# First full version of the four-stage hybrid layer: hand-synchronised attention, then chunked FFN, tanh scan and second FFN pipelined over five engines

A Trainium2 kernel in raw Bass, reviewed for correctness before it was run.

## The reference

~~~python
import numpy as np
import jax
import jax.numpy as jnp
def _softmax(x, axis=-1):
    return jax.nn.softmax(x, axis=axis)
def _gelu(x):
    return jax.nn.gelu(x, approximate=True)
def _silu(x):
    return jax.nn.silu(x)
def _sigmoid(x):
    return jax.nn.sigmoid(x)
def _layernorm(x, axis=-1, eps=1e-05):
    m = jnp.mean(x, axis=axis, keepdims=True)
    v = jnp.var(x, axis=axis, keepdims=True)
    return (x - m) / jnp.sqrt(v + eps)
def _scatter_add(tgt, idx, src, axis=0):
    return tgt.at[idx].add(src)
def _segment_sum(src, seg, n):
    return jax.ops.segment_sum(src, seg, n)
kernel_name = 'mk_hybrid_d1_jaxref_r8_48d409'
def setup_inputs(seed: int=0):
    np.random.seed(seed)
    _w = jnp.asarray
    def _L0_attn_a_setup():
        import jax, jax.numpy as jnp
        import numpy as np
        GAMMA = 0.9
        SCALE_BASE = 512.0
        def _xpos(x, downscale=False):
            B, L, D = x.shape
            half = D // 2
            scale_vec = (jnp.arange(0, D, 2, dtype=jnp.float32) + 0.4 * D) / (1.4 * D)
            power = jnp.arange(L, dtype=jnp.float32) / SCALE_BASE
            scale = scale_vec[None, :] ** power[:, None]
            if downscale:
                scale = 1.0 / scale
            inv_freq = 1.0 / 10000.0 ** (jnp.arange(half, dtype=jnp.float32) / half)
            sinusoid = jnp.arange(L, dtype=jnp.float32)[:, None] * inv_freq[None, :]
            sin = jnp.repeat(jnp.sin(sinusoid) * scale, 2, axis=-1)
            cos = jnp.repeat(jnp.cos(sinusoid) * scale, 2, axis=-1)
            x_even = x[..., 0::2]
            x_odd = x[..., 1::2]
            rot = jnp.stack((-x_odd, x_even), axis=-1).reshape(x.shape)
            return x * cos + rot * sin
        def _get_D(seq_len):
            n = jnp.arange(seq_len, dtype=jnp.float32)[:, None]
            m = jnp.arange(seq_len, dtype=jnp.float32)[None, :]
            D = GAMMA ** jnp.abs(n - m)
            return D
        key = jax.random.key(seed)
        k1, k2, k3, k4 = jax.random.split(key, 4)
        B, L, H, Dh = (8, 256, 128, 128)
        X = jax.random.normal(k1, (B, L, H), dtype=jnp.float32)
        W_Q = jax.random.normal(k2, (H, Dh), dtype=jnp.float32) / H
        W_K = jax.random.normal(k3, (H, Dh), dtype=jnp.float32) / H
        W_V = jax.random.normal(k4, (H, Dh), dtype=jnp.float32) / H
        return {'X': X, 'W_Q': W_Q, 'W_K': W_K, 'W_V': W_V}
    _L0_attn_a_in = _L0_attn_a_setup()
    def _L0_attn_b_setup():
        import jax, jax.numpy as jnp
        import numpy as np
        DIM = 128
        STATE = 32
        B, S = (4, 512)
        key = jax.random.key(seed)
        ks = jax.random.split(key, 8)
        sc_b = 1.0 / np.sqrt(DIM)
        sc_c = 1.0 / np.sqrt(STATE)
        return {'x': jax.random.normal(ks[0], (B, S, DIM), dtype=jnp.float32), 'A': jax.random.normal(ks[1], (STATE,), dtype=jnp.float32) * 0.02, 'B_w': jax.random.uniform(ks[2], (STATE, DIM), minval=-sc_b, maxval=sc_b), 'B_b': jax.random.uniform(ks[3], (STATE,), minval=-sc_b, maxval=sc_b), 'C_w': jax.random.uniform(ks[4], (DIM, STATE), minval=-sc_c, maxval=sc_c), 'C_b': jax.random.uniform(ks[5], (DIM,), minval=-sc_c, maxval=sc_c), 'D_w': jax.random.uniform(ks[6], (DIM, DIM), minval=-sc_b, maxval=sc_b), 'D_b': jax.random.uniform(ks[7], (DIM,), minval=-sc_b, maxval=sc_b)}
    _L0_attn_b_in = _L0_attn_b_setup()
    def _L0_ffn_setup():
        import jax, jax.numpy as jnp
        import numpy as np
        B, S, D = (4, 64, 128)
        E, K, H = (64, 8, 32)
        ES, HS = (2, 256)
        key = jax.random.key(seed)
        ks = jax.random.split(key, 8)
        scale = 0.02
        rn = lambda k, shape, s: jax.random.normal(k, shape, jnp.float32) * s
        return {'x': rn(ks[0], (B, S, D), 1.0), 'router_w': rn(ks[1], (D, E), scale), 'router_b': jnp.zeros((E,), jnp.float32), 'w1': rn(ks[2], (E, D, H), scale), 'b1': jnp.zeros((E, H), jnp.float32), 'w2': rn(ks[3], (E, H, D), scale), 'b2': jnp.zeros((E, D), jnp.float32), 'sw1': rn(ks[4], (ES, D, HS), scale), 'sb1': jnp.zeros((ES, HS), jnp.float32), 'sw2': rn(ks[5], (ES, HS, D), scale), 'sb2': jnp.zeros((ES, D), jnp.float32)}
    _L0_ffn_in = _L0_ffn_setup()
    _d = {'L0_attn_a_X': _L0_attn_a_in['X'], 'L0_attn_a_W_Q': _L0_attn_a_in['W_Q'], 'L0_attn_a_W_K': _L0_attn_a_in['W_K'], 'L0_attn_a_W_V': _L0_attn_a_in['W_V'], 'L0_attn_b_A': _L0_attn_b_in['A'], 'L0_attn_b_B_w': _L0_attn_b_in['B_w'], 'L0_attn_b_B_b': _L0_attn_b_in['B_b'], 'L0_attn_b_C_w': _L0_attn_b_in['C_w'], 'L0_attn_b_C_b': _L0_attn_b_in['C_b'], 'L0_attn_b_D_w': _L0_attn_b_in['D_w'], 'L0_attn_b_D_b': _L0_attn_b_in['D_b'], 'L0_ffn_router_w': _L0_ffn_in['router_w'], 'L0_ffn_router_b': _L0_ffn_in['router_b'], 'L0_ffn_w1': _L0_ffn_in['w1'], 'L0_ffn_b1': _L0_ffn_in['b1'], 'L0_ffn_w2': _L0_ffn_in['w2'], 'L0_ffn_b2': _L0_ffn_in['b2'], 'L0_ffn_sw1': _L0_ffn_in['sw1'], 'L0_ffn_sb1': _L0_ffn_in['sb1'], 'L0_ffn_sw2': _L0_ffn_in['sw2'], 'L0_ffn_sb2': _L0_ffn_in['sb2']}
    _x0 = _d['L0_attn_a_X']
    _d['L0_attn_a_X'] = jax.random.normal(jax.random.fold_in(jax.random.key(seed), 1), (8, 512, 128), dtype=_x0.dtype)
    del _x0
    return _d
def reference(L0_attn_a_X, L0_attn_a_W_Q, L0_attn_a_W_K, L0_attn_a_W_V, L0_attn_b_A, L0_attn_b_B_w, L0_attn_b_B_b, L0_attn_b_C_w, L0_attn_b_C_b, L0_attn_b_D_w, L0_attn_b_D_b, L0_ffn_router_w, L0_ffn_router_b, L0_ffn_w1, L0_ffn_b1, L0_ffn_w2, L0_ffn_b2, L0_ffn_sw1, L0_ffn_sb1, L0_ffn_sw2, L0_ffn_sb2):
    def _L0_attn_a_ref(X, W_Q, W_K, W_V):
        import jax, jax.numpy as jnp
        import numpy as np
        GAMMA = 0.9
        SCALE_BASE = 512.0
        def _xpos(x, downscale=False):
            B, L, D = x.shape
            half = D // 2
            scale_vec = (jnp.arange(0, D, 2, dtype=jnp.float32) + 0.4 * D) / (1.4 * D)
            power = jnp.arange(L, dtype=jnp.float32) / SCALE_BASE
            scale = scale_vec[None, :] ** power[:, None]
            if downscale:
                scale = 1.0 / scale
            inv_freq = 1.0 / 10000.0 ** (jnp.arange(half, dtype=jnp.float32) / half)
            sinusoid = jnp.arange(L, dtype=jnp.float32)[:, None] * inv_freq[None, :]
            sin = jnp.repeat(jnp.sin(sinusoid) * scale, 2, axis=-1)
            cos = jnp.repeat(jnp.cos(sinusoid) * scale, 2, axis=-1)
            x_even = x[..., 0::2]
            x_odd = x[..., 1::2]
            rot = jnp.stack((-x_odd, x_even), axis=-1).reshape(x.shape)
            return x * cos + rot * sin
        def _get_D(seq_len):
            n = jnp.arange(seq_len, dtype=jnp.float32)[:, None]
            m = jnp.arange(seq_len, dtype=jnp.float32)[None, :]
            D = GAMMA ** jnp.abs(n - m)
            return D
        B, L, H = X.shape
        D = _get_D(L)
        Q = _xpos(X @ W_Q)
        K = _xpos(X @ W_K, downscale=True)
        V = X @ W_V
        scores = jnp.einsum('bqd,bkd->bqk', Q, K)
        p_attn = jax.nn.softmax(scores, axis=-1)
        p_attn = p_attn * D[None, :, :]
        return jnp.einsum('bqk,bkv->bqv', p_attn, V)
    def _L0_attn_b_ref(x, A, B_w, B_b, C_w, C_b, D_w, D_b):
        import jax, jax.numpy as jnp
        import numpy as np
        DIM = 128
        STATE = 32
        B, S = (4, 512)
        Bu = jnp.einsum('bsd,nd->bsn', x, B_w) + B_b
        Du = jnp.einsum('bsd,ed->bse', x, D_w) + D_b
        Aexp = jnp.exp(A)[None, :]
        state0 = jnp.zeros((x.shape[0], A.shape[0]), dtype=x.dtype)
        def step(state, bu_t):
            state = jnp.tanh(state * Aexp + bu_t)
            return (state, state)
        _, states = jax.lax.scan(step, state0, jnp.swapaxes(Bu, 0, 1))
        states = jnp.swapaxes(states, 0, 1)
        y = jnp.einsum('bsn,en->bse', states, C_w) + C_b + Du
        return y
    def _L0_ffn_ref(x, router_w, router_b, w1, b1, w2, b2, sw1, sb1, sw2, sb2):
        import jax, jax.numpy as jnp
        import numpy as np
        B, S, D = (4, 64, 128)
        E, K, H = (64, 8, 32)
        ES, HS = (2, 256)
        b_, s_, d_ = x.shape
        xf = x.reshape(-1, d_)
        probs = jax.nn.softmax(xf @ router_w + router_b, axis=-1)
        tw, ti = jax.lax.top_k(probs, K)
        tw = tw / jnp.sum(tw, axis=-1, keepdims=True)
        def body(acc, p):
            W1, B1, W2, B2, e = p
            h = jax.nn.silu(xf @ W1 + B1) @ W2 + B2
            cw = jnp.sum(jnp.where(ti == e, tw, 0.0), axis=-1)
            return (acc + cw[:, None] * h, None)
        routed, _ = jax.lax.scan(body, jnp.zeros_like(xf), (w1, b1, w2, b2, jnp.arange(w1.shape[0])))
        def shared_mlp(W1, B1, W2, B2):
            return jax.nn.silu(xf @ W1 + B1) @ W2 + B2
        shared = jnp.sum(jax.vmap(shared_mlp)(sw1, sb1, sw2, sb2), axis=0)
        return (routed + shared).reshape(b_, s_, d_)
    x = L0_attn_a_X
    x = x + _L0_attn_a_ref(_layernorm(x, axis=-1), L0_attn_a_W_Q, L0_attn_a_W_K, L0_attn_a_W_V)
    x = x + _L0_ffn_ref(_layernorm(x, axis=-1), L0_ffn_router_w, L0_ffn_router_b, L0_ffn_w1, L0_ffn_b1, L0_ffn_w2, L0_ffn_b2, L0_ffn_sw1, L0_ffn_sb1, L0_ffn_sw2, L0_ffn_sb2)
    x = x + _L0_attn_b_ref(_layernorm(x, axis=-1), L0_attn_b_A, L0_attn_b_B_w, L0_attn_b_B_b, L0_attn_b_C_w, L0_attn_b_C_b, L0_attn_b_D_w, L0_attn_b_D_b)
    x = x + _L0_ffn_ref(_layernorm(x, axis=-1), L0_ffn_router_w, L0_ffn_router_b, L0_ffn_w1, L0_ffn_b1, L0_ffn_w2, L0_ffn_b2, L0_ffn_sw1, L0_ffn_sb1, L0_ffn_sw2, L0_ffn_sb2)
    return x
_drawn_inputs = setup_inputs
def setup_inputs(seed=0):
    import zlib
    import numpy as np
    out = dict(_drawn_inputs(seed))
    spreads = {'L0_ffn_router_b': (0.0, 0.1),
     'L0_ffn_b1': (0.0, 0.8),
     'L0_ffn_b2': (0.0, 0.1),
     'L0_ffn_sb1': (0.0, 0.1),
     'L0_ffn_sb2': (0.0, 0.1)}
    factors = {'L0_attn_a_W_Q': 8.0,
     'L0_attn_a_W_K': 8.0,
     'L0_attn_a_W_V': 8.0,
     'L0_attn_b_A': 6.345,
     'L0_ffn_w1': 7.891,
     'L0_ffn_w2': 7.116}
    for name, (base, spread) in spreads.items():
        noise = np.random.default_rng([zlib.crc32(name.encode()), seed]).standard_normal(out[name].shape)
        drawn = base * np.exp(spread * noise) if base else spread * noise
        out[name] = jnp.asarray(drawn.astype(out[name].dtype))
    for name, factor in factors.items():
        out[name] = (out[name] * factor).astype(out[name].dtype)
    return out
~~~

## The kernel

A first version; none has passed the check yet.

The kernel runs xPos attention with a post-softmax decay for eight batches. It then streams eight 64-token chunks through MoE FFN, tanh state scan and the same MoE FFN again. Closed-form counters (`fills`, `norms`, `job`) give many of the semaphore targets of the streamed part, for Python integers at the ends and for a loop register in the steady state. The FFN's first products use hi/lo float32r splits in three matmuls to stay near fp32. The scan's tiny steps are interleaved between FFN slots on ScalarE and VectorE.

~~~python
from contextlib import ExitStack
import numpy as np
import concourse.bass as bass
from concourse import mybir
F32 = mybir.dt.float32
F32R = mybir.dt.float32r
ALU = mybir.AluOpType
ACT = mybir.ActivationFunctionType
AX_X = mybir.AxisListType.X
P = 128
NB, L, D = 8, 512, 128
NE, HE = 64, 32
TC = 64
NC = L // TC
G = NB // 2
NS = 4
NR = NE * HE // P
NH = NS + NR
STATE = 32
LAG = 2
NSB = 4
EPS = 1e-5
GAMMA = 0.9
SCALE_BASE = 512.0
STEPS_PER_SLOT = 2
LOWEST = -3.0e38
SIDE = {
    "finish2": (3, NC + 2, 1, 0),
    "prepare2": (2, NC + 1, 2, 1),
    "finish1": (0, NC - 1, 1, 0),
    "prepare1": (-1, NC - 2, 3, 1),
    "scan_out": (1, NC, 0, 1),
    "scan_in": (0, NC - 1, 1, 2),
}
STEADY = (3, NC - 1)
def has(task, c):
    return not isinstance(c, int) or SIDE[task][0] <= c <= SIDE[task][1]
def before(task, c):
    lo, hi = SIDE[task][:2]
    return max(0, min(c - lo, hi - lo + 1)) if isinstance(c, int) else c - lo
def fills(bank, task, c):
    total = 0
    for name, row in SIDE.items():
        if row[2 + bank]:
            total = total + before(name, c) * row[2 + bank]
    for name, row in SIDE.items():
        if name == task:
            break
        if has(name, c):
            total = total + row[2 + bank]
    return total
def norms(task, c):
    order = ("prepare2", "prepare1", "scan_in")
    total = NB
    for name in order:
        total = total + before(name, c)
    for name in order[:order.index(task)]:
        if has(name, c):
            total = total + 1
    return total
def job(second, c):
    if not isinstance(c, int):
        return 2 * c - 2 + second
    first_before = max(0, min(c, NC))
    second_before = max(0, min(c - 2, NC))
    return first_before + second_before + (1 if second and 0 <= c < NC else 0)
def program(nc, X, Wqk, Wv, ropes, Dtab, ident, W1, W2, B1, B2, SB2, RW, RB, Sel, Acol, BwT, Bb, Ck,
            CD, DwT, out):
    ctx = ExitStack()
    with ctx:
        def sb(name, shape, dt=F32):
            return ctx.enter_context(nc.sbuf_tensor(name, shape, dt))
        def sem(name):
            return ctx.enter_context(nc.semaphore(name))
        ps = [ctx.enter_context(nc.psum_tensor(f"bank{i}", [P, 512], F32)) for i in range(8)]
        scores_ps, pT_ps, heads_ps = ps[0:2], ps[2:4], ps[4]
        proj_ps, side_ps = [ps[5], ps[7]], ps[6]
        hid_ps, gate_ps, y_ps, side = ps[0:2], ps[2:4], ps[4:6], ps[6:8]
        wqk = sb("wqk", [P, 4, D])
        wv = sb("wv", [P, D])
        rope = sb("rope", [P, 4, L])
        dtab = sb("dtab", [P, 4, L])
        idn = sb("idn", [P, P])
        w1raw = sb("w1raw", [P, NH * P])
        w1h = sb("w1h", [P, NH * P], F32R)
        w1l = sb("w1l", [P, NH * P], F32R)
        w2 = sb("w2", [P, NH, D])
        b1 = sb("b1", [P, NH])
        b2raw = sb("b2raw", [P, D])
        b2h = sb("b2h", [P, D], F32R)
        b2l = sb("b2l", [P, D], F32R)
        sb2 = sb("sb2", [P, 2])
        sb2sum = sb("sb2sum", [P, 1])
        rw = sb("rw", [P, NE])
        rb = sb("rb", [P, NE])
        selraw = sb("selraw", [P, NR * P])
        sel = sb("sel", [P, NR * P], F32R)
        acol = sb("acol", [P, 1])
        aexp = sb("aexp", [P, 1])
        bwT = sb("bwT", [P, STATE])
        bb = sb("bb", [P, 1])
        ck = sb("ck", [P, G, D])
        cd = sb("cd", [2, D])
        ones2 = sb("ones2", [2, P])
        dwT = sb("dwT", [P, D])
        mhalf = sb("mhalf", [P, 4])
        stats = sb("stats", [P, 4, 6])
        mv = sb("mv", [P, 4, 2])
        veps = sb("veps", [P, 4])
        rstd = sb("rstd", [P, 4])
        xn = sb("xn", [P, 4, D])
        xT = sb("xT", [P, 512])
        xin = sb("xin", [P, 4, D])
        rot = sb("rot", [P, 4, L])
        qT = sb("qT", [P, L])
        kT = sb("kT", [P, L])
        v = sb("v", [P, 4, D])
        nmax = sb("nmax", [P, 4])
        rsum = sb("rsum", [P, 4])
        rinv = sb("rinv", [P, 4])
        p = sb("p", [P, 2, L])
        pd = sb("pd", [P, 4, L])
        heads = sb("heads", [P, NB, L])
        xres = sb("xres", [P, G, D])
        headc = sb("headc", [P, NB, TC])
        x1 = sb("x1", [P, G, D])
        x2 = sb("x2", [P, G, D])
        x2d = sb("x2d", [P, G, D])
        x3 = sb("x3", [P, G, D])
        x3keep = sb("x3keep", [P, G, D])
        fin = sb("fin", [P, G, D])
        xh = [sb(f"xh{i}", [P, 512], F32R) for i in range(2)]
        xl = [sb(f"xl{i}", [P, 512], F32R) for i in range(2)]
        gateT = [sb(f"gateT{i}", [P, 512], F32R) for i in range(2)]
        lg = sb("lg", [P, 2, G, NE])
        top = sb("top", [P, G, 8])
        ex = sb("ex", [P, 2, G, NE])
        gsum = sb("gsum", [P, G])
        ginv = sb("ginv", [P, G])
        gate = sb("gate", [P, G, NE])
        gate2 = sb("gate2", [P, G, 2, NE])
        hid = sb("hid", [P, NSB, 512])
        yT = sb("yT", [P, 512])
        bu = sb("bu", [P, 2, TC])
        st = sb("st", [P, 2, TC])
        u = sb("u", [P, 2])
        w_attn = sem("w_attn")
        w_ffn = sem("w_ffn")
        consts_ready = sem("consts_ready")
        split_hi = sem("split_hi")
        split_done = sem("split_done")
        aexp_ready = sem("aexp_ready")
        x_in = sem("x_in")
        ln_step = sem("ln_step")
        rstd_ready = sem("rstd_ready")
        lnT_ps = sem("lnT_ps")
        xT_ready = sem("xT_ready")
        proj_done = sem("proj_done")
        rot_step = sem("rot_step")
        qk_ready = sem("qk_ready")
        v_ps = sem("v_ps")
        v_ready = sem("v_ready")
        scores_done = sem("scores_done")
        max_ready = sem("max_ready")
        exp_ready = sem("exp_ready")
        norm_step = sem("norm_step")
        pT_done = sem("pT_done")
        pd_ready = sem("pd_ready")
        av_done = sem("av_done")
        heads_ready = sem("heads_ready")
        xres_in = sem("xres_in")
        headc_ready = sem("headc_ready")
        filled = [sem("side0_filled"), sem("side1_filled")]
        emptied = [sem("side0_emptied"), sem("side1_emptied")]
        keep_ready = sem("keep_ready")
        xh_ready = sem("xh_ready")
        xl_ready = sem("xl_ready")
        route_step = sem("route_step")
        gexp_ready = sem("gexp_ready")
        hid_done = sem("hid_done")
        gateb_done = sem("gateb_done")
        silu_ready = sem("silu_ready")
        gated_ready = sem("gated_ready")
        used = sem("used")
        y_done = sem("y_done")
        yT_ready = sem("yT_ready")
        u_ready = sem("u_ready")
        st_ready = sem("st_ready")
        st_zero = sem("st_zero")
        stored = sem("stored")
        ROUTE = 9
        attn_loads = [(wqk[:], Wqk), (wv[:], Wv), (rope[:], ropes), (idn[:], ident), (dtab[:], Dtab)]
        ffn_loads = [(w1raw[:], W1), (w2[:], W2), (b1[:], B1), (b2raw[:], B2), (sb2[:], SB2), (rw[:], RW),
                     (rb[:], RB), (selraw[:], Sel), (acol[:], Acol), (bwT[:], BwT), (bb[:], Bb),
                     (ck[:], Ck), (cd[:], CD), (dwT[:], DwT)]
        ALL_ATTN, ALL_FFN = 16 * len(attn_loads), 16 * len(ffn_loads)
        x_by_batch = X.rearrange("b (k p) d -> b p k d", p=P)
        x_by_chunk = X.rearrange("(k g) (c t) d -> c g t k d", g=2, t=TC)
        out_by_chunk = out.rearrange("(k g) (c t) d -> c g t k d", g=2, t=TC)
        def iterations(eng, body):
            for c in range(-1, STEADY[0]):
                body(c)
            with eng.Fori(*STEADY) as c:
                body(c)
            for c in range(STEADY[1], NC + 3):
                body(c)
        FINISH = 2
        PREP = 3
        SCAN_OUT = 13
        SCAN_IN = 14
        def first_slot(c):
            return (0 <= c < NC) if isinstance(c, int) else True
        def second_slot(c):
            return (2 <= c < NC + 2) if isinstance(c, int) else True
        def scans(c):
            return (1 <= c <= NC) if isinstance(c, int) else True
        def slots(c, main, step, stages):
            for half in (0, 1):
                real = (first_slot, second_slot)[half](c)
                for j in range(NH):
                    at = half * NH + j
                    t = at * STEPS_PER_SLOT
                    if scans(c) and t < TC and step:
                        step(c, t)
                    if real and main:
                        main(half, c, j)
                    for s in range(t + 1, t + STEPS_PER_SLOT):
                        if scans(c) and s < TC and step:
                            step(c, s)
                    stages(half, c, j)
        def stage(half, c, j, task, at, where):
            first = {"finish2": 0, "prepare2": 0, "finish1": 1, "prepare1": 1, "scan_out": 1, "scan_in": 1}
            return half == first[task] and has(task, c) and j == at + where
        block = ctx.enter_context(nc.Block())
        @block.sync
        def _(sp):
            sp.dma_start(xin[:], x_by_batch[0]).then_inc(x_in, 16)
            for dst, src in attn_loads:
                sp.dma_start(dst, src).then_inc(w_attn, 16)
            with sp.Fori(1, NB) as b:
                sp.wait_ge(ln_step, 4 * b)
                sp.dma_start(xin[:], x_by_batch[bass.ds(b, 1)].rearrange("o p k d -> (o p) k d")).then_inc(x_in, 16)
            def body(c):
                if has("finish2", c):
                    sp.wait_ge(emptied[0], fills(0, "finish2", c) + 1)
                    for g in range(2):
                        dst = out_by_chunk[bass.ds(c - 3, 1), g].rearrange("o t k d -> (o t) k d")
                        sp.dma_start(dst, fin[g * TC:(g + 1) * TC]).then_inc(stored, 16)
                if has("prepare1", c):
                    if not isinstance(c, int) or c >= 0:
                        sp.wait_ge(emptied[0], fills(0, "prepare1", c - 1) + 1)
                    for g in range(2):
                        src = x_by_chunk[bass.ds(c + 1, 1), g].rearrange("o t k d -> (o t) k d")
                        sp.dma_start(xres[g * TC:(g + 1) * TC], src).then_inc(xres_in, 16)
            iterations(sp, body)
            sp.wait_ge(stored, 32 * NC)
        @block.gpsimd
        def _(pool):
            nc.gpsimd.memset(mhalf[:], -0.5)
            nc.gpsimd.memset(ones2[:], 1.0)
            nc.gpsimd.memset(st[:, :, TC - 1], 0.0).then_inc(consts_ready, 1)
            def inv_std(n):
                pool.wait_ge(ln_step, 4 * n + 3)
                nc.gpsimd.tensor_tensor(rstd[:], veps[:], mhalf[:], ALU.pow).then_inc(rstd_ready, 1)
            def rotated(b):
                for i, dst in enumerate((qT, kT)):
                    pool.wait_ge(rot_step, 4 * b + 2 * i + 2)
                    nc.gpsimd.tensor_tensor(dst[:], rot[:, 2 * i], rot[:, 2 * i + 1], ALU.add).then_inc(qk_ready, 1)
            pool.wait_ge(consts_ready, 1)
            inv_std(0)
            pool.wait_ge(w_ffn, ALL_FFN)
            nc.gpsimd.tensor_scalar(w1h[:], w1raw[:], 1.0, 0.0, ALU.mult, ALU.add)
            nc.gpsimd.tensor_scalar(b2h[:], b2raw[:], 1.0, 0.0, ALU.mult, ALU.add)
            nc.gpsimd.tensor_scalar(sel[:], selraw[:], 1.0, 0.0, ALU.mult, ALU.add).then_inc(split_hi, 1)
            rotated(0)
            with pool.Fori(1, NB) as b:
                inv_std(b)
                rotated(b)
            def stages(half, c, j):
                for i, task in enumerate(("prepare1", "prepare2")):
                    if stage(half, c, j, task, PREP, 1):
                        inv_std(norms(task, c))
                    if stage(half, c, j, task, PREP, 4):
                        pool.wait_ge(consts_ready, 1)
                        pool.wait_ge(emptied[0], fills(0, task, c) + (2 if i == 0 else 1))
                        nc.gpsimd.tensor_scalar(xh[i][:], xT[:], 1.0, 0.0, ALU.mult, ALU.add).then_inc(xh_ready, 1)
                if stage(half, c, j, "scan_in", SCAN_IN, 0):
                    inv_std(norms("scan_in", c))
            iterations(pool, lambda c: slots(c, None, None, stages))
        @block.scalar
        def _(act):
            def attend_exp(b, i):
                act.wait_ge(max_ready, 4 * b + i + 1)
                if i >= 2 or not isinstance(b, int) or b > 0:
                    act.wait_ge(pT_done, 4 * b + i - 1)
                nc.scalar.activation(p[:, i % 2], scores_ps[i % 2][:], ACT.Exp, bias=nmax[:, i:i + 1],
                                     accum_out=rsum[:, i:i + 1]).then_inc(exp_ready, 1)
            def copy_xT(b):
                act.wait_ge(lnT_ps, b + 1)
                nc.scalar.copy(xT[:], side_ps[:]).then_inc(xT_ready, 1)
            def copy_v(b):
                act.wait_ge(v_ps, b + 1)
                nc.scalar.copy(v[:].rearrange("p k d -> p (k d)"), side_ps[:]).then_inc(v_ready, 1)
            def copy_heads(b):
                act.wait_ge(av_done, b + 1)
                dst = heads[:, bass.ds(b, 1)].rearrange("p o t -> p (o t)")
                nc.scalar.copy(dst, heads_ps[:]).then_inc(heads_ready, 1)
            for dst, src in ffn_loads:
                act.dma_start(dst, src).then_inc(w_ffn, 16)
            copy_xT(0)
            copy_v(0)
            def attention(b, more):
                for i in range(4):
                    attend_exp(b, i)
                if more:
                    copy_xT(b + 1)
                copy_heads(b)
                if more:
                    copy_v(b + 1)
            attention(0, True)
            with act.Fori(1, NB - 1) as b:
                attention(b, True)
            attention(NB - 1, False)
            act.wait_ge(w_ffn, ALL_FFN)
            nc.scalar.activation(aexp[:], acol[:], ACT.Exp).then_inc(aexp_ready, 1)
            def main(half, c, j):
                n = job(half, c) * NH + j
                act.wait_ge(hid_done, n + 1)
                if not isinstance(n, int) or n >= NSB:
                    act.wait_ge(used, n - NSB + 1)
                nc.scalar.activation(hid[:, j % NSB], hid_ps[j % 2][:], ACT.Silu, bias=b1[:, j:j + 1]).then_inc(silu_ready, 1)
            def step(c, t):
                act.wait_ge(u_ready, (c - 1) * TC + t + 1)
                nc.scalar.activation(st[:, :, t], u[:], ACT.Tanh).then_inc(st_ready, 1)
            def stages(half, c, j):
                for i, task in enumerate(("finish1", "finish2")):
                    if stage(half, c, j, task, FINISH, 0):
                        n = job(0, c) if i == 0 else job(1, c - 1)
                        act.wait_ge(y_done, n + 1)
                        nc.scalar.activation(yT[:], y_ps[i][:], ACT.Identity, bias=sb2sum[:]).then_inc(yT_ready, 1)
                for i, task in enumerate(("prepare1", "prepare2")):
                    first = 1 if i == 0 else 0
                    if i == 0 and stage(half, c, j, task, PREP, 0):
                        if isinstance(c, int) and c < 0:
                            act.wait_ge(heads_ready, NB)
                        else:
                            act.wait_ge(filled[0], fills(0, task, c - 1) + 1)
                        src = heads[:, :, bass.ds((c + 1) * TC, TC)]
                        nc.scalar.copy(headc[:], src).then_inc(headc_ready, 1)
                    if stage(half, c, j, task, PREP, 3):
                        act.wait_ge(filled[0], fills(0, task, c) + first + 1)
                        nc.scalar.copy(xT[:], side[0][:]).then_inc(emptied[0], 1)
                    if stage(half, c, j, task, PREP, 6):
                        act.wait_ge(route_step, job(i, c + 1 - i) * ROUTE + 3)
                        nc.scalar.activation(ex[:], lg[:], ACT.Exp).then_inc(gexp_ready, 1)
                    if stage(half, c, j, task, PREP, 8):
                        act.wait_ge(filled[0], fills(0, task, c) + first + 2)
                        nc.scalar.copy(gateT[i][:], side[0][:]).then_inc(emptied[0], 1)
                if stage(half, c, j, "scan_in", SCAN_IN, 2):
                    act.wait_ge(filled[0], fills(0, "scan_in", c) + 1)
                    nc.scalar.copy(xT[:], side[0][:]).then_inc(emptied[0], 1)
            iterations(act, lambda c: slots(c, main, step, stages))
        @block.vector
        def _(dve):
            def ln_stats(n, x):
                for k in range(4):
                    last = nc.vector.bn_stats(stats[:, k], x[:, k])
                last.then_inc(ln_step, 1)
                dve.wait_ge(consts_ready, 1)
                dve.wait_ge(ln_step, 4 * n + 1)
                for k in range(4):
                    last = nc.vector.bn_aggr(mv[:, k], stats[:, k])
                last.then_inc(ln_step, 1)
                dve.wait_ge(ln_step, 4 * n + 2)
                nc.vector.tensor_scalar(veps[:], mv[:, :, 1], EPS, None, ALU.add).then_inc(ln_step, 1)
            def ln_apply(n, x):
                dve.wait_ge(rstd_ready, n + 1)
                for k in range(4):
                    last = nc.vector.tensor_scalar(xn[:, k], x[:, k], mv[:, k, 0:1], rstd[:, k:k + 1],
                                                   ALU.subtract, ALU.mult)
                last.then_inc(ln_step, 1)
            def rotate(b, i):
                dve.wait_ge(proj_done, 2 * b + i + 1)
                if not isinstance(b, int) or b > 0:
                    dve.wait_ge(qk_ready, 2 * b + i - 1)
                for h in range(2):
                    nc.vector.tensor_tensor(rot[:, 2 * i + h], proj_ps[h][:], rope[:, 2 * i + h], ALU.mult).then_inc(rot_step, 1)
            def neg_max(b, i):
                dve.wait_ge(scores_done, 4 * b + i + 1)
                nc.vector.tensor_reduce(nmax[:, i:i + 1], scores_ps[i % 2][:], AX_X, ALU.max, negate=True).then_inc(max_ready, 1)
            def normalise(b, i):
                dve.wait_ge(exp_ready, 4 * b + i + 1)
                nc.vector.reciprocal(rinv[:, i:i + 1], rsum[:, i:i + 1]).then_inc(norm_step, 1)
                dve.wait_ge(norm_step, 8 * b + 2 * i + 1)
                nc.vector.tensor_scalar(p[:, i % 2], p[:, i % 2], rinv[:, i:i + 1], None, ALU.mult).then_inc(norm_step, 1)
            def decay(b, i):
                dve.wait_ge(pT_done, 4 * b + i + 1)
                if i == 0 and (not isinstance(b, int) or b > 0):
                    dve.wait_ge(av_done, b)
                cols = slice(i * P, (i + 1) * P)
                nc.vector.tensor_tensor(pd[:, :, cols], pT_ps[i % 2][:].rearrange("p (k q) -> p k q", k=4),
                                        dtab[:, :, cols], ALU.mult).then_inc(pd_ready, 1)
            def attention(b, more):
                neg_max(b, 0)
                neg_max(b, 1)
                if more:
                    dve.wait_ge(x_in, 16 * (b + 2))
                    ln_stats(b + 1, xin)
                neg_max(b, 2)
                normalise(b, 0)
                neg_max(b, 3)
                normalise(b, 1)
                if more:
                    ln_apply(b + 1, xin)
                decay(b, 0)
                normalise(b, 2)
                decay(b, 1)
                normalise(b, 3)
                if more:
                    rotate(b + 1, 0)
                decay(b, 2)
                decay(b, 3)
                if more:
                    rotate(b + 1, 1)
            dve.wait_ge(x_in, 16)
            ln_stats(0, xin)
            ln_apply(0, xin)
            dve.wait_ge(w_attn, ALL_ATTN)
            rotate(0, 0)
            rotate(0, 1)
            dve.wait_ge(split_hi, 1)
            nc.vector.tensor_tensor(w1l[:], w1raw[:], w1h[:].bitcast(F32), ALU.subtract)
            nc.vector.tensor_tensor(b2l[:], b2raw[:], b2h[:].bitcast(F32), ALU.subtract)
            nc.vector.tensor_tensor(sb2sum[:], sb2[:, 0:1], sb2[:, 1:2], ALU.add).then_inc(split_done, 1)
            attention(0, True)
            with dve.Fori(1, NB - 1) as b:
                attention(b, True)
            attention(NB - 1, False)
            dve.wait_ge(aexp_ready, 1)
            def main(half, c, j):
                if j < NS:
                    return
                n = job(half, c) * NH + j
                r = job(half, c) * NR + j - NS
                dve.wait_ge(silu_ready, n + 1)
                dve.wait_ge(gateb_done, r + 1)
                nc.vector.tensor_tensor(hid[:, j % NSB], gate_ps[j % 2][:], hid[:, j % NSB], ALU.mult).then_inc(gated_ready, 1)
            def step(c, t):
                s = (c - 1) * TC + t
                if t == 0:
                    dve.wait_ge(emptied[1], fills(1, "scan_in", c - 1) + 1)
                if not isinstance(s, int) or s > 0:
                    dve.wait_ge(st_ready, s)
                nc.vector.scalar_tensor_tensor(u[:], st[:, :, (t - 1) % TC], aexp[:], bu[:, :, t],
                                               ALU.mult, ALU.add).then_inc(u_ready, 1)
            def flat(x):
                return x[:].rearrange("p k d -> p (k d)")
            def spread(cols, n):
                return cols.broadcast_to([P, G, n])
            def stages(half, c, j):
                for i, task in enumerate(("finish1", "finish2")):
                    if stage(half, c, j, task, FINISH, 0):
                        dve.wait_ge(filled[0], fills(0, task, c) + 1)
                        if i == 0:
                            nc.vector.tensor_tensor(flat(x2), side[0][:], flat(x1), ALU.add).then_inc(emptied[0], 1)
                        else:
                            if not isinstance(c, int) or c > 3:
                                dve.wait_ge(stored, 32 * (c - 3))
                            nc.vector.tensor_tensor(flat(fin), side[0][:], flat(x3keep), ALU.add).then_inc(emptied[0], 1)
                for i, task in enumerate(("prepare1", "prepare2")):
                    x = (x1, x3keep)[i]
                    u1 = fills(1, task, c)
                    if stage(half, c, j, task, PREP, 1):
                        if i == 0:
                            u0 = fills(0, task, c)
                            dve.wait_ge(filled[0], u0 + 1)
                            dve.wait_ge(xres_in, 32 * (c + 2))
                            nc.vector.tensor_tensor(flat(x1), side[0][:], flat(xres), ALU.add).then_inc(emptied[0], 1)
                            dve.wait_ge(emptied[0], u0 + 1)
                        else:
                            dve.wait_ge(emptied[1], fills(1, "scan_out", c - 1) + 1)
                            nc.vector.tensor_copy(flat(x3keep), flat(x3)).then_inc(keep_ready, 1)
                            dve.wait_ge(keep_ready, c - 1)
                        ln_stats(norms(task, c), x)
                    if stage(half, c, j, task, PREP, 2):
                        ln_apply(norms(task, c), x)
                    q = job(i, c + 1 - i)
                    r = q * ROUTE
                    if stage(half, c, j, task, PREP, 4):
                        dve.wait_ge(filled[1], u1 + 1)
                        nc.vector.tensor_tensor(lg[:, 0], side[1][:, 0:G * NE].rearrange("p (k e) -> p k e", k=G),
                                                rb[:].rearrange("p (o e) -> p o e", o=1).broadcast_to([P, G, NE]),
                                                ALU.add).then_inc(emptied[1], 1)
                        dve.wait_ge(consts_ready, 1)
                        dve.wait_ge(emptied[1], u1 + 1)
                        for k in range(G):
                            last = nc.vector.max(top[:, k], lg[:, 0, k])
                        last.then_inc(route_step, 1)
                        dve.wait_ge(consts_ready, 1)
                        dve.wait_ge(route_step, r + 1)
                        for k in range(G):
                            last = nc.vector.match_replace(lg[:, 1, k], top[:, k], lg[:, 0, k], LOWEST)
                        last.then_inc(route_step, 1)
                        dve.wait_ge(route_step, r + 2)
                        for h in range(2):
                            last = nc.vector.tensor_tensor(lg[:, h], lg[:, h], spread(top[:, :, 0:1], NE), ALU.subtract)
                        last.then_inc(route_step, 1)
                        dve.wait_ge(xh_ready, q + 1)
                        nc.vector.tensor_tensor(xl[i][:], xT[:], xh[i][:].bitcast(F32), ALU.subtract).then_inc(xl_ready, 1)
                    if stage(half, c, j, task, PREP, 7):
                        dve.wait_ge(gexp_ready, q + 1)
                        nc.vector.tensor_tensor(gate[:], ex[:, 0], ex[:, 1], ALU.subtract).then_inc(route_step, 1)
                        dve.wait_ge(route_step, r + 4)
                        nc.vector.tensor_reduce(gsum[:], gate[:], AX_X, ALU.add).then_inc(route_step, 1)
                        dve.wait_ge(route_step, r + 5)
                        nc.vector.reciprocal(ginv[:], gsum[:]).then_inc(route_step, 1)
                        dve.wait_ge(route_step, r + 6)
                        nc.vector.tensor_tensor(gate[:], gate[:], spread(ginv[:].rearrange("p (k o) -> p k o", o=1), NE), ALU.mult).then_inc(route_step, 1)
                        dve.wait_ge(route_step, r + 7)
                        nc.vector.tensor_copy(gate2[:, :, 0].bitcast(F32R), gate[:]).then_inc(route_step, 1)
                        dve.wait_ge(route_step, r + 8)
                        nc.vector.tensor_tensor(gate2[:, :, 1].bitcast(F32R), gate[:], gate2[:, :, 0], ALU.subtract).then_inc(route_step, 1)
                if stage(half, c, j, "scan_out", SCAN_OUT, 0):
                    dve.wait_ge(filled[1], fills(1, "scan_out", c) + 1)
                    nc.vector.tensor_tensor(flat(x3), side[1][:], flat(x2d), ALU.add).then_inc(emptied[1], 1)
                if stage(half, c, j, "scan_in", SCAN_IN, 0):
                    dve.wait_ge(emptied[0], fills(0, "finish1", c) + 1)
                    ln_stats(norms("scan_in", c), x2)
                if stage(half, c, j, "scan_in", SCAN_IN, 1):
                    ln_apply(norms("scan_in", c), x2)
                if stage(half, c, j, "scan_in", SCAN_IN, 3):
                    dve.wait_ge(filled[1], fills(1, "scan_in", c) + 1)
                    nc.vector.tensor_scalar(bu[:].rearrange("p g t -> p (g t)"), side[1][:, 0:2 * TC], bb[:], None,
                                            ALU.add).then_inc(emptied[1], 1)
                if stage(half, c, j, "scan_in", SCAN_IN, 4):
                    dve.wait_ge(filled[1], fills(1, "scan_in", c) + 2)
                    nc.vector.tensor_tensor(flat(x2d), side[1][:], flat(x2), ALU.add).then_inc(emptied[1], 1)
            iterations(dve, lambda c: slots(c, main, step, stages))
        @block.tensor
        def _(pe):
            def transpose4(dst, parts):
                for k in range(4):
                    last = nc.tensor.transpose(dst[:, k * P:(k + 1) * P], parts(k), idn[:])
                return last
            def transposed_x(b):
                pe.wait_ge(ln_step, 4 * b + 4)
                if not isinstance(b, int) or b > 0:
                    pe.wait_ge(v_ready, b)
                transpose4(side_ps, lambda k: xn[:, k]).then_inc(lnT_ps, 1)
            def project(b, i):
                if i == 0:
                    pe.wait_ge(xT_ready, b + 1)
                if not isinstance(b, int) or b > 0 or i > 0:
                    pe.wait_ge(rot_step, 4 * b + 2 * i)
                for h in range(2):
                    last = nc.tensor.matmul(proj_ps[h][:], wqk[:, 2 * i + h], xT[:], start=True, stop=True)
                last.then_inc(proj_done, 1)
            def values(b):
                pe.wait_ge(xT_ready, b + 1)
                for k in range(4):
                    last = nc.tensor.matmul(side_ps[:, k * P:(k + 1) * P], xT[:, k * P:(k + 1) * P], wv[:],
                                            start=True, stop=True)
                last.then_inc(v_ps, 1)
            def score(b, i):
                if i == 0:
                    pe.wait_ge(qk_ready, 2 * b + 2)
                if i >= 2:
                    pe.wait_ge(exp_ready, 4 * b + i - 1)
                nc.tensor.matmul(scores_ps[i % 2][:], qT[:, i * P:(i + 1) * P], kT[:], start=True, stop=True).then_inc(scores_done, 1)
            def weights(b, i):
                pe.wait_ge(norm_step, 8 * b + 2 * i + 2)
                if i >= 2:
                    pe.wait_ge(pd_ready, 4 * b + i - 1)
                transpose4(pT_ps[i % 2], lambda k: p[:, i % 2, k * P:(k + 1) * P]).then_inc(pT_done, 1)
            def attend(b):
                pe.wait_ge(pd_ready, 4 * b + 4)
                pe.wait_ge(v_ready, b + 1)
                if not isinstance(b, int) or b > 0:
                    pe.wait_ge(heads_ready, b)
                for k in range(4):
                    last = nc.tensor.matmul(heads_ps[:], v[:, k], pd[:, k], start=(k == 0), stop=(k == 3))
                last.then_inc(av_done, 1)
            def attention(b, more):
                for i in range(4):
                    score(b, i)
                weights(b, 0)
                weights(b, 1)
                if more:
                    transposed_x(b + 1)
                    project(b + 1, 0)
                weights(b, 2)
                weights(b, 3)
                if more:
                    project(b + 1, 1)
                attend(b)
                if more:
                    values(b + 1)
            pe.wait_ge(w_attn, ALL_ATTN)
            transposed_x(0)
            project(0, 0)
            project(0, 1)
            values(0)
            attention(0, True)
            with pe.Fori(1, NB - 1) as b:
                attention(b, True)
            attention(NB - 1, False)
            pe.wait_ge(split_done, 1)
            pe.wait_ge(consts_ready, 1)
            def second_product(half, c, j):
                q = job(half, c)
                if j < NS:
                    pe.wait_ge(silu_ready, q * NH + j + 1)
                else:
                    pe.wait_ge(gated_ready, q * NR + j - NS + 1)
                nc.tensor.matmul(y_ps[half][:], w2[:, j], hid[:, j % NSB], start=(j == 0), stop=False).then_inc(used, 1)
                if j == NH - 1:
                    nc.tensor.matmul(y_ps[half][:], b2l[:], gateT[half][:], start=False, stop=False)
                    nc.tensor.matmul(y_ps[half][:], b2h[:], gateT[half][:], start=False, stop=True).then_inc(y_done, 1)
            def main(half, c, j):
                q = job(half, c)
                n = q * NH + j
                r = q * NR + j - NS
                if j == 0:
                    pe.wait_ge(xl_ready, q + 1)
                if not isinstance(n, int) or n >= 2:
                    pe.wait_ge(silu_ready, n - 1)
                cols = slice(j * P, (j + 1) * P)
                nc.tensor.matmul(hid_ps[j % 2][:], w1l[:, cols], xh[half][:], start=True, stop=False)
                nc.tensor.matmul(hid_ps[j % 2][:], w1h[:, cols], xl[half][:], start=False, stop=False)
                nc.tensor.matmul(hid_ps[j % 2][:], w1h[:, cols], xh[half][:], start=False, stop=True).then_inc(hid_done, 1)
                if j >= NS:
                    if j == NS:
                        task, at = (("prepare1", c - 1), ("prepare2", c))[half]
                        pe.wait_ge(emptied[0], fills(0, task, at) + (3 if half == 0 else 2))
                    if not isinstance(r, int) or r >= 2:
                        pe.wait_ge(gated_ready, r - 1)
                    g = j - NS
                    nc.tensor.matmul(gate_ps[j % 2][:], sel[:, g * P:(g + 1) * P], gateT[half][:],
                                     start=True, stop=True).then_inc(gateb_done, 1)
                if j >= LAG:
                    second_product(half, c, j - LAG)
            def fill(bank, task, c, k):
                n = fills(bank, task, c) + k
                if not isinstance(n, int) or n > 0:
                    pe.wait_ge(emptied[bank], n)
            def stages(half, c, j):
                before_c = c if half else c - 1
                if (first_slot if half else second_slot)(before_c) and j < LAG:
                    if not (isinstance(before_c, int) and before_c < 0):
                        second_product(1 - half, before_c, NH - LAG + j)
                for i, task in enumerate(("finish1", "finish2")):
                    if stage(half, c, j, task, FINISH, 0):
                        pe.wait_ge(yT_ready, (job(0, c) if i == 0 else job(1, c - 1)) + 1)
                        fill(0, task, c, 0)
                        transpose4(side[0], lambda k: yT[:, k * P:(k + 1) * P]).then_inc(filled[0], 1)
                for i, task in enumerate(("prepare1", "prepare2")):
                    k0 = 1 if i == 0 else 0
                    if i == 0 and stage(half, c, j, task, PREP, 1):
                        pe.wait_ge(headc_ready, c + 2)
                        fill(0, task, c, 0)
                        transpose4(side[0], lambda k: headc[:, 2 * k:2 * k + 2].rearrange("p g t -> p (g t)")).then_inc(filled[0], 1)
                    if stage(half, c, j, task, PREP, 3):
                        pe.wait_ge(ln_step, 4 * norms(task, c) + 4)
                        fill(0, task, c, k0)
                        transpose4(side[0], lambda k: xn[:, k]).then_inc(filled[0], 1)
                    if stage(half, c, j, task, PREP, 4):
                        pe.wait_ge(emptied[0], fills(0, task, c) + k0 + 1)
                        fill(1, task, c, 0)
                        for k in range(G):
                            last = nc.tensor.matmul(side[1][:, k * NE:(k + 1) * NE], xT[:, k * P:(k + 1) * P], rw[:],
                                                    start=True, stop=True)
                        last.then_inc(filled[1], 1)
                    if stage(half, c, j, task, PREP, 8):
                        pe.wait_ge(route_step, (job(i, c + 1 - i) + 1) * ROUTE)
                        fill(0, task, c, k0 + 1)
                        transpose4(side[0], lambda k: gate2[:, k].rearrange("p h e -> p (h e)")).then_inc(filled[0], 1)
                if stage(half, c, j, "scan_out", SCAN_OUT, 0):
                    pe.wait_ge(st_ready, c * TC)
                    fill(1, "scan_out", c, 0)
                    for k in range(G):
                        last = nc.tensor.matmul(side[1][:, k * P:(k + 1) * P], st[:].rearrange("p g t -> p (g t)"),
                                                ck[:, k], start=True, stop=True)
                    last.then_inc(filled[1], 1)
                if stage(half, c, j, "scan_in", SCAN_IN, 2):
                    pe.wait_ge(ln_step, 4 * norms("scan_in", c) + 4)
                    fill(0, "scan_in", c, 0)
                    transpose4(side[0], lambda k: xn[:, k]).then_inc(filled[0], 1)
                if stage(half, c, j, "scan_in", SCAN_IN, 3):
                    pe.wait_ge(emptied[0], fills(0, "scan_in", c) + 1)
                    fill(1, "scan_in", c, 0)
                    for k in range(G):
                        last = nc.tensor.matmul(side[1][k * STATE:(k + 1) * STATE, 0:P], bwT[:], xT[:, k * P:(k + 1) * P],
                                                start=True, stop=True)
                    last.then_inc(filled[1], 1)
                if stage(half, c, j, "scan_in", SCAN_IN, 4):
                    fill(1, "scan_in", c, 1)
                    for k in range(G):
                        dst = side[1][:, k * P:(k + 1) * P]
                        nc.tensor.matmul(dst, xT[:, k * P:(k + 1) * P], dwT[:], start=True, stop=False)
                        last = nc.tensor.matmul(dst, ones2[:], cd[:], start=False, stop=True)
                    last.then_inc(filled[1], 1)
            iterations(pe, lambda c: slots(c, main, None, stages))
def tables():
    half = D // 2
    f = np.float32
    scale_vec = (np.arange(0, D, 2, dtype=f) + f(0.4 * D)) / f(1.4 * D)
    power = np.arange(L, dtype=f) / f(SCALE_BASE)
    scale = (scale_vec[None, :] ** power[:, None]).astype(f)
    inv_freq = (f(1.0) / f(10000.0) ** (np.arange(half, dtype=f) / f(half))).astype(f)
    angle = np.arange(L, dtype=f)[:, None] * inv_freq[None, :]
    sign = np.where(np.arange(D) % 2 == 0, f(-1), f(1))[None, :]
    rows = []
    for s in (scale, f(1.0) / scale):
        rows.append(np.repeat(np.cos(angle) * s, 2, axis=-1).T)
        rows.append((np.repeat(np.sin(angle) * s, 2, axis=-1) * sign).T)
    ropes = np.ascontiguousarray(np.stack(rows, axis=1), dtype=f)
    k = np.arange(L).reshape(4, P).T[:, :, None]
    decay = (GAMMA ** np.abs(k - np.arange(L)[None, None, :])).astype(f)
    sel = np.zeros((P, NR, P), f)
    for j in range(NR):
        for m in range(P):
            e = j * (P // HE) + m // HE
            sel[e, j, m] = sel[NE + e, j, m] = 1.0
    return ropes, decay, np.eye(P, dtype=f), sel.reshape(P, NR * P)
def kernel(**inputs):
    import concourse.bacc as bacc
    from concourse.bass_utils import run_bass_kernel_spmd
    a = {k.replace("L0_", ""): np.asarray(v) for k, v in inputs.items()}
    swap = np.arange(D) ^ 1
    wq, wk = a["attn_a_W_Q"], a["attn_a_W_K"]
    ropes, decay, eye, sel = tables()
    ck = np.zeros((P, G, D), np.float32)
    for k in range(G):
        ck[k * STATE:(k + 1) * STATE, k] = a["attn_b_C_w"].T
    w1 = np.concatenate([a["ffn_sw1"].transpose(1, 0, 2).reshape(D, NS * P),
                         a["ffn_w1"].transpose(1, 0, 2).reshape(D, NR * P)], axis=1)
    w2 = np.concatenate([a["ffn_sw2"].reshape(NS, P, D), a["ffn_w2"].reshape(NR, P, D)]).transpose(1, 0, 2)
    b1 = np.concatenate([a["ffn_sb1"].reshape(NS, P), a["ffn_b1"].reshape(NR, P)]).T
    arrays = {
        "X": a["attn_a_X"],
        "Wqk": np.stack([wq, wq[:, swap], wk, wk[:, swap]], axis=1),
        "Wv": a["attn_a_W_V"], "ropes": ropes, "Dtab": decay, "ident": eye,
        "W1": w1, "W2": w2, "B1": b1, "B2": np.concatenate([a["ffn_b2"]] * 2), "SB2": a["ffn_sb2"].T,
        "RW": a["ffn_router_w"], "RB": np.tile(a["ffn_router_b"][None], (P, 1)), "Sel": sel,
        "Acol": np.tile(a["attn_b_A"], G)[:, None], "BwT": a["attn_b_B_w"].T,
        "Bb": np.tile(a["attn_b_B_b"], G)[:, None], "Ck": ck,
        "CD": np.stack([a["attn_b_C_b"], a["attn_b_D_b"]]), "DwT": a["attn_b_D_w"].T,
    }
    arrays = {k: np.ascontiguousarray(x) for k, x in arrays.items()}
    nc = bacc.Bacc("TRN2", target_bir_lowering=False, num_devices=1)
    aps = [nc.dram_tensor(k, x.shape, F32, kind="ExternalInput").ap() for k, x in arrays.items()]
    out = nc.dram_tensor("out", (NB, L, D), F32, kind="ExternalOutput").ap()
    program(nc, *aps, out)
    r = run_bass_kernel_spmd(nc, [arrays], core_ids=[0])
    return r.results[0]["out"]
~~~

## The check

The check is the build for the chip, then a run in the instruction-level simulator with its race detector on. The run must end, and the outputs must be finite and agree with the reference within bounds. The ways it can end:

A. it passes
B. a data race: two accesses to the same memory (SBUF, PSUM or DRAM) that nothing orders, a PSUM bank conflict among them
C. a semaphore race: a wait that different increments can meet, or an increment or clear that is not ordered with a wait and can change what the wait sees
D. deadlock or hang: instructions wait on each other for ever, whether the build finds the cycle, the simulator stops, or the run times out
E. NaN or inf turns up in an output or on the way
F. wrong values: finite, but they differ from the reference by more than the check allows
G. a read of memory that was never written or still holds another tile's data, or an access out of bounds
H. the build refuses the kernel: no space, an operand or instruction that the hardware rules do not allow, or a check of the builder such as low-precision accumulation
I. the chip stops the program with an error

## The review, before the run

**Side banks, the riskiest part.** Banks 6 and 7 serve six tasks. Every PE fill goes through `fill(...)`, which waits for all earlier `emptied` counts, and every drain waits for its own `filled` count. VectorE and ScalarE both increment `emptied[0]`, but the PE sits between any two increments, so they are totally ordered and no wait can be met by the wrong one.
- Program order on bank 0 is finish2, prepare2 ×2, finish1, prepare1 ×3, scan_in. Bank 1 is prepare2, prepare1, scan_out, scan_in ×2. Both match the order and counts in `SIDE`.

**Register form of the counters.** `Fori(3, 7)` must agree with the clamped integer form.
- The doubtful use is `fills(0, "prepare1", c - 1)` at c=3. The finish2 term becomes -1, but the unconditional in-iteration +1 for finish2 cancels it, giving the true count.
- `job(0, c+1)` at c=6 is 12 both ways, and `job(1, c-1)` at c=3 is 3 both ways.
- `ROUTE = 9` matches three increments at `PREP+4` plus six at `PREP+7`.
- `ln_step` rises by four per norm. The first FFN norm is index 8, so the PE waits for 36.

**FFN buffers.**
- `hid` has four slots. ScalarE waits `used >= n - NSB + 1`, and the PE has issued that product two slots earlier, or in stages 0 and 1 across a job boundary. No cycle forms.
- `hid_ps` is released by `silu_ready >= n - 1` and `gate_ps` by `gated_ready >= r - 1`. `y_ps` is released by `yT_ready`, which the PE waits on in the finish stage.
- `xh`, `xl` and `gateT` are rewritten in the half opposite to their use, after transposes that follow the last reading matmul in PE order.
- `xT` is read by Pool and VectorE. ScalarE's next overwrite follows the gate transpose, which waits for all nine `route_step` increments, and the last six of those come after `xl` on VectorE.

**Scan.** `st_ready >= s` and `u_ready` alternate strictly. All 64 steps end at half 1, j=11, before scan_out at j=13. `st` is overwritten only after VectorE has seen scan_out's `filled[1]`. `bu` is guarded at t=0, and `st[..., 63]` is zeroed under `consts_ready`.

**Same-engine read-after-write.** VectorE waits on its own increments for stats, mv, `x1`, `x2`, `x3`, `x3keep`, `lg`, `top`, `gate`, `gate2` and `rinv`. `x2d` is covered through the PE's bank-1 fill wait. ScalarE waits `heads_ready` before reading `heads`.

**Attention.** `p`, `pd`, `rot`, `qT`/`kT`, `v` and `xn` reuse were each followed for b and b+1, and all are ordered. At the handover, banks 0–3 and 5–7 are covered by the waits on `pd_ready`, `qk_ready` and `v_ready`. Bank 4 is covered by `headc_ready`, which follows `heads_ready`.

**DMA.** `xres_in` is waited at 32(c+2) and `stored` at 32(c-3). Both are full totals with no later transfer in flight. The final wait is 256 for eight chunks.

**PSUM flags.** Groups sharing a bank are opened and closed one after another. The four 32-row outputs of the `bwT` product lie in separate quadrants, so the zero-region rule on the Trainium skill's PSUM page is respected.

**Space and layout.** SBUF comes to about 176 KiB per partition, under the roughly 208 KiB usable. Eight one-bank PSUM tensors fill PSUM exactly. `ropes`, `Sel`, the doubled `B2`, `Ck` and the batch order `(k g)` agree with the reference.

**Numerics.** `LOWEST - top` stays finite and its exp is 0, so the gate is the renormalised top 8. Router logits are full fp32. A near tie between the eighth and ninth expert could flip for an isolated token.

**Least trusted.** First, builder acceptance of `ALU.pow` on gpsimd, float32r outputs, register-valued waits and an fp32 output at partition 96. Second, the assumption that an increment on the `last` of a group covers the earlier members, which in-order completion supports. No line here contradicts either.

Chances: A 0.62, B 0.09, C 0.04, D 0.05, E 0.02, F 0.08, G 0.02, H 0.07, I 0.01.

Forecast: A

## The result

The version failed with a data race.

~~~text
RaceCondition: Single-core race (core 0)
WRITE(x3keep) without proper synchronization with prior op READ(x3keep) which is DVE instruction #1642, but this WRITE is only synchronized with DVE instructions through #1641.
Prior Instruction I-4367 : DVE TensorTensor wait:S[stored]>=192 out=[dt.float32@fin_set:[[512, 128], [1, 512]]] in=[dt.float32@bank6_set:[[512, 128], [1, 512]], dt.float32@x3keep_set:[[512, 128], [1, 512]]] op=AluOpType.add  update:S[side0_emptied]++1
Current Instruction I-4369 : DVE TensorCopy wait:S[side1_emptied]>=39 out=[dt.float32@x3keep_set:[[512, 128], [1, 512]]] in=[dt.float32@x3_set:[[512, 128], [1, 512]]]  update:S[keep_ready]++1
~~~

## The repair

A later version passed the same check. Against the failing version:

~~~diff
--- before.py
+++ after.py
@@ -232,6 +232,11 @@
             first = {"finish2": 0, "prepare2": 0, "finish1": 1, "prepare1": 1, "scan_out": 1, "scan_in": 1}
             return half == first[task] and has(task, c) and j == at + where
         block = ctx.enter_context(nc.Block())
+        def wait_apart(eng, semaphore, count):
+            if not isinstance(count, int):
+                count = eng.to_reg(count)
+            eng.wait_ge(consts_ready, 1)
+            eng.wait_ge(semaphore, count)
         @block.sync
         def _(sp):
             sp.dma_start(xin[:], x_by_batch[0]).then_inc(x_in, 16)
@@ -281,8 +286,7 @@
                     if stage(half, c, j, task, PREP, 1):
                         inv_std(norms(task, c))
                     if stage(half, c, j, task, PREP, 4):
-                        pool.wait_ge(consts_ready, 1)
-                        pool.wait_ge(emptied[0], fills(0, task, c) + (2 if i == 0 else 1))
+                        wait_apart(pool, emptied[0], fills(0, task, c) + (2 if i == 0 else 1))
                         nc.gpsimd.tensor_scalar(xh[i][:], xT[:], 1.0, 0.0, ALU.mult, ALU.add).then_inc(xh_ready, 1)
                 if stage(half, c, j, "scan_in", SCAN_IN, 0):
                     inv_std(norms("scan_in", c))
@@ -366,8 +370,7 @@
                 for k in range(4):
                     last = nc.vector.bn_stats(stats[:, k], x[:, k])
                 last.then_inc(ln_step, 1)
-                dve.wait_ge(consts_ready, 1)
-                dve.wait_ge(ln_step, 4 * n + 1)
+                wait_apart(dve, ln_step, 4 * n + 1)
                 for k in range(4):
                     last = nc.vector.bn_aggr(mv[:, k], stats[:, k])
                 last.then_inc(ln_step, 1)
@@ -475,10 +478,14 @@
                             u0 = fills(0, task, c)
                             dve.wait_ge(filled[0], u0 + 1)
                             dve.wait_ge(xres_in, 32 * (c + 2))
+                            if has("finish1", c):
+                                dve.wait_ge(emptied[0], fills(0, "finish1", c) + 1)
                             nc.vector.tensor_tensor(flat(x1), side[0][:], flat(xres), ALU.add).then_inc(emptied[0], 1)
                             dve.wait_ge(emptied[0], u0 + 1)
                         else:
                             dve.wait_ge(emptied[1], fills(1, "scan_out", c - 1) + 1)
+                            if has("finish2", c):
+                                dve.wait_ge(emptied[0], fills(0, "finish2", c) + 1)
                             nc.vector.tensor_copy(flat(x3keep), flat(x3)).then_inc(keep_ready, 1)
                             dve.wait_ge(keep_ready, c - 1)
                         ln_stats(norms(task, c), x)
@@ -491,13 +498,11 @@
                         nc.vector.tensor_tensor(lg[:, 0], side[1][:, 0:G * NE].rearrange("p (k e) -> p k e", k=G),
                                                 rb[:].rearrange("p (o e) -> p o e", o=1).broadcast_to([P, G, NE]),
                                                 ALU.add).then_inc(emptied[1], 1)
-                        dve.wait_ge(consts_ready, 1)
-                        dve.wait_ge(emptied[1], u1 + 1)
+                        wait_apart(dve, emptied[1], u1 + 1)
                         for k in range(G):
                             last = nc.vector.max(top[:, k], lg[:, 0, k])
                         last.then_inc(route_step, 1)
-                        dve.wait_ge(consts_ready, 1)
-                        dve.wait_ge(route_step, r + 1)
+                        wait_apart(dve, route_step, r + 1)
                         for k in range(G):
                             last = nc.vector.match_replace(lg[:, 1, k], top[:, k], lg[:, 0, k], LOWEST)
                         last.then_inc(route_step, 1)
~~~

## Which parts matter

Each of these was run through the same check:

- only the part of the repair at lines 235 to 235 (from `@block.sync`) of the failing version: failed with a data race, as before
- only the part of the repair at lines 478 to 478 (from `nc.vector.tensor_tensor(flat(x1), side[0][:], flat(xres), ALU.add).the`) of the failing version: failed with a data race, as before
- only the part of the repair at lines 482 to 482 (from `nc.vector.tensor_copy(flat(x3keep), flat(x3)).then_inc(keep_ready, 1)`) of the failing version: passed the check

## Why

The fault is a same-engine write-after-read on `x3keep`. In the finish2 stage VectorE reads it: `nc.vector.tensor_tensor(flat(fin), side[0][:], flat(x3keep), ALU.add).then_inc(emptied[0], 1)`. Two slots later, in prepare2, VectorE overwrites it: `nc.vector.tensor_copy(flat(x3keep), flat(x3)).then_inc(keep_ready, 1)`. The copy's only own wait is `dve.wait_ge(emptied[1], fills(1, "scan_out", c - 1) + 1)`, which concerns the previous trip's scan_out drain. The wait on `keep_ready` stands after the copy and orders only the reads that follow it.

**The trip.** `stored>=192` is `32 * (c - 3)`, so c = 9, in the unrolled tail. The other wait agrees. `fills(1, "scan_out", 8)` is 6 (prepare2) + 8 (prepare1) + 7 (scan_out) + 16 (scan_in) + 1 (this trip's prepare2) = 38, and one more is the printed 39.

**Why "through #1641".** The finish2 add waits for `filled[0]`. That fill follows `yT_ready`, `y_done` and the last `gated_ready` of job(1, 8). By count, the last VectorE instruction before the add is that gated multiply, at c = 8, half 1, j = 19, so it is most likely #1641. The scan_out drain is older still, at j = 13. Nothing the copy waits for shows that #1642, the add, has finished.

**Why earlier trips were quiet.** finish2 and prepare2 meet in trips 3 to 9. In trips 3 to 8, `scans(c)` is true and steps t = 6 to 9 run between the add (j = 2) and the copy (j = 4). Step 6's `u_ready` comes from an instruction behind the add. ScalarE's tanh waits for it, and step 7 waits for that tanh through `st_ready`. That round trip happens to show that the add is done. At c = 9, `scans(9)` and `first_slot(9)` are both false, so neither steps nor gated multiplies lie between, and the accidental ordering is gone.

**What removes it.** The two lines before the copy, `if has("finish2", c):` with `dve.wait_ge(emptied[0], fills(0, "finish2", c) + 1)`, passed the check alone. At c = 9, `fills(0, "finish2", 9)` is 6 + 14 + 8 + 24 + 8 = 60. The add makes the 61st increment, and prepare2's own bank-0 increments come later. So the wait is met exactly by the completion of the read. That is a real ordering edge, not a way to hide the report. It cannot deadlock: the add precedes it on VectorE, and at c = 2 `has` leaves it out.

**What is not needed.** The similar wait before the `x1` add failed alone with the same race, and it is redundant. That add waits for `filled[0]`, and the PE makes that fill only after `fill(0, task, c, 0)` has seen finish1's drain, which is the read of `x1`.

The definition of `wait_apart` alone also failed as before, as an uncalled helper must. Its call sites were not run separately. Since the `x3keep` wait passes without them, they are not needed for this check. Why they were added is not settled by the evidence.

## On a chip

Harm on a chip is not established. The Trainium skill's PSUM page calls VectorE's queue strict FIFO, and the wrong data that its VectorE page reports between two unsynchronised VectorE instructions are stale reads after a write, not a write overtaking an earlier read. The VectorE page also says that a next instruction that is not held starts before the pipeline drain has ended, and it gives no measurement of this case, so safety is not shown either.

## The review in hindsight

The review's step "Same-engine read-after-write. VectorE waits on its own increments for stats, mv, `x1`, `x2`, `x3`, `x3keep`" asked only whether a value is ready before it is read. It did not ask whether the old value had been read before VectorE overwrote it. For the reads of `x3keep` after the copy that step was right, since `keep_ready` covers them; that wait stands after the copy and says nothing of the read before it.

Listing the readers and writers of `x3keep` would have shown it. The finish2 add reads at j = 2, the prepare2 copy writes at j = 4, and the copy waits on bank 1 while the read posts on bank 0. The review also checked the clamped counters at the loop's edges but did not ask which interleaved work disappears there. `SIDE` gives finish2 (3, 10) and prepare2 (2, 9), while `scans` ends at 8, so trip 9 has both with no scan step between them.

The counter arithmetic it reported was not the fault. It gave B 0.09.

## What to carry to other kernels

In hand-synchronised code under a race detector, check write-after-read on one engine as well as read-after-write: program order alone did not satisfy this check. For each overwritten buffer, find the wait that proves each earlier reader has finished, and make sure it stands before the write. Then repeat the check in the prologue and epilogue trips, where interleaved work that supplied the ordering by accident may be absent. A drain that reads a refilled bank can inherit the order from the refill, as `x1` did; the `x3keep` copy, between two SBUF buffers, had no such refill to wait for.
